# A change to a kernel

A Trainium2 kernel in raw Bass. Each change is traced through the code before it is run; then its result is given, and at the end why.

## The inputs

From the reference program:

~~~python
kernel_name = 'mk_flamingo_gated_d4_seqx_r8_5fb62d'
~~~

The reference program's inputs, by name, type and shape:

~~~text
x: float32 [4, 256, 256]
itok_BxS_13_99985: int32 [4, 256]
ctx_2048: float32 [4, 256, 256]
mask_Bx1xSxS_fk0: float32 [4, 1, 256, 256]
g_xattn: float32 [4]
g_ffn: float32 [4]
L0_ffn_gate_w: float32 [32, 256]
L0_ffn_Wg: float32 [32, 256, 96]
L0_ffn_Wu: float32 [32, 256, 96]
L0_ffn_Wd: float32 [32, 96, 256]
L0_ffn_cWg: float32 [16, 256, 128]
L0_ffn_cWu: float32 [16, 256, 128]
L0_ffn_cWd: float32 [16, 128, 256]
L1_xattn_Wq: float32 [256, 256]
L1_xattn_bq: float32 [256]
L1_xattn_Wkv: float32 [256, 512]
L1_xattn_bkv: float32 [512]
L1_xattn_Wp: float32 [256, 256]
L1_xattn_bp: float32 [256]
L1_ffn_gate_weight: float32 [128, 256]
L1_ffn_gate_up_proj: float32 [48, 192, 256]
L1_ffn_down_proj: float32 [48, 256, 96]
L1_ffn_old_to_new: int32 [128]
L2_xattn_Wq: float32 [256, 256]
L2_xattn_Wk: float32 [256, 256]
L2_xattn_Wv: float32 [256, 256]
L2_xattn_Wo: float32 [256, 256]
L2_xattn_gate: float32 [1, 32, 1, 1]
L2_ffn_gate_w: float32 [2, 256]
L2_ffn_w_gate: float32 [2, 1024, 256]
L2_ffn_w_up: float32 [2, 1024, 256]
L2_ffn_w_down: float32 [2, 256, 1024]
L3_ffn_w_gate: float32 [256, 8]
L3_ffn_w_gate_up: float32 [8, 256, 256]
L3_ffn_w_down: float32 [8, 128, 256]
L3_ffn_w_sh_gate_up: float32 [256, 1024]
L3_ffn_w_sh_down: float32 [512, 256]
~~~

## The kernel

This version passes the check below. Parts that the changes do not touch are left out, as marked.

~~~python
from contextlib import ExitStack
import numpy as np
import concourse.bass as bass
from concourse import mybir
F32 = mybir.dt.float32
F16 = mybir.dt.float16
I16 = mybir.dt.int16
I32 = mybir.dt.int32
ALU = mybir.AluOpType
ACT = mybir.ActivationFunctionType
AX = mybir.AxisListType
RMAX = bass.bass_isa.ReduceOp.max
P = 128
D = 256
KT = D // P
B, S = 4, 256
T = B * S
# ... lines 18 to 27 stand in the diff
RING = 4
# ... lines 29 to 39 stand in the diff
WS = 64.0
CS = 256.0
HS = 16.0
GS = 256.0
KS = 64.0
XW = 1.0 / (XS * WS)
# ... lines 46 to 75 left out
ADAPTER_VALUE_LAG = 10
ADAPTER_HEADS = (0, 2, 1, 3)
# ... lines 78 to 85 stand in the diff
            return ctx.enter_context(nc.sbuf_tensor(name, shape, dt))
        def sem(name):
            return ctx.enter_context(nc.semaphore(name))
        s2_all = ctx.enter_context(nc.psum_tensor("s2_all", [P, 6, 512], F32))
        bank = [s2_all[:, i, :] for i in range(6)]
# ... lines 91 to 95 left out
        xn = sb("xn", [P, NT, D])
        xt_hi = sb("xt_hi", [P, KT, T], F16)
        xt_lo = sb("xt_lo", [P, KT, T], F16)
        c_hi = sb("c_hi", [P, KT, T], F16)
        c_lo = sb("c_lo", [P, KT, T], F16)
# ... lines 101 to 104 left out
        w_in = sb("w_in", [P, RING, 3 * D])
        w_hi = sb("w_hi", [P, RING, 3 * D], F16)
        w_lo = sb("w_lo", [P, RING, 3 * D], F16)
        sel = sb("sel", [P, SEL_BLOCKS * P], F16)
        cwt = sb("cwt", [P, T], F16)
        ffbuf = sb("ffbuf", [P, 3 * T])
# ... lines 111 to 113 left out
        hid_hi = sb("hid_hi", [P, 2, HALF], F16)
        hid_lo = sb("hid_lo", [P, 2, HALF], F16)
        ident = sb("ident", [P, P])
        ident16 = sb("ident16", [P, P], F16)
        zeros16 = sb("zeros16", [P, HALF], F16)
        g_raw = sb("g_raw", [P, LAYERS])
        g_tanh = sb("g_tanh", [P, LAYERS])
# ... lines 121 to 127 left out
        ws_col = sb("ws_col", [P, 1])
        scratch = sb("scratch", [P, 3])
        weights = sb("weights", [P, NT, 64])
        wsplit = sb("wsplit", [P, NT, P], F16)
# ... lines 132 to 135 left out
        region = sb("region", [P, 6 * NT * D])
# ... lines 137 to 149 left out
        picks = region[:, o:o + NT * KEPT // 2].bitcast(F16).rearrange("p (t e) -> p t e", t=NT)
# ... lines 151 to 162 left out
        new_w = region[:, o:o + NT * KEPT].rearrange("p (t e) -> p t e", t=NT)
# ... lines 164 to 181 left out
        ag = sb("ag", [P, 16 * T], F16)
# ... lines 183 to 201 left out
        VC = L4_DIM + 1
# ... lines 203 to 205 left out
        ahl = region[:, 2 * R:2 * R + NT * NSPLIT * VC].bitcast(F16).rearrange("p (a t c) -> p a t c", a=2, t=NT)
        mask_sb = ffbuf[:, 0:2 * T].rearrange("p (b q k) -> p b q k", b=B, q=2)
        masked = ffbuf[:, 2 * T:3 * T].rearrange("p (s h k) -> p s h k", s=2, h=2)
        amax_f = small[:, 7, 8:16].rearrange("p (t h) -> p t h", t=2)
# ... lines 210 to 227 stand in the diff
        ln_std = sem("ln_std")
        ln_xn = sem("ln_xn")
# ... lines 230 to 232 left out
        w_land = [sem(f"w_land{j}") for j in range(RING)]
        w_split = sem("w_split")
        blk_done = sem("blk_done")
# ... lines 236 to 255 left out
        m_pick = sem("m_pick")
# ... lines 257 to 272 left out
        a4_ce = sem("a4_ce")
# ... lines 274 to 300 left out
        a4_alo = sem("a4_alo")
# ... lines 302 to 311 stand in the diff
        def n_split(k):
# ... lines 313 to 337 left out
        def _(sp):
# ... lines 339 to 357 left out
            def weight_blocks(it0, it1):
                with sp.Fori(it0, it1) as it:
                    for j in range(RING):
                        sp.wait_ge(w_split, it * RING + (j + 1 - RING))
                        sp.dma_start(w_in[:, j, :], w_blocks[bass.ds(it * RING + j, 1)].rearrange("a p n -> (a p) n")
                                     ).then_inc(w_land[j], 16)
# ... lines 364 to 389 left out
            def turn_probabilities4():
                for kind in (2, 1, 0):
                    turn_heads4(0, kind)
                for n in range(L4_ALL):
                    g, u = n // L4_UNITS, n % L4_UNITS
                    sp.wait_ge(a4_lo, n + 1)
                    if n >= P4T_BUFS:
                        sp.wait_ge(G[4, "pv"], n + 1 - P4T_BUFS)
                    sp.dma_start(p4_t[n % P4T_BUFS].rearrange("p (k q) -> p k q", k=NT), p4_hl[n % HL_BUFS],
                                 transpose=True).then_inc(p4_turned[n % HL_BUFS], 16)
                    if u % 4 == 2:
# ... lines 401 to 412 stand in the diff
        @block.gpsimd
        def _(pool):
            n_own = [0]
            def split(blk, j, l):
                used = (1 + PRODUCTS[l]) * D
                hi, lo, w = w_hi[:, j, 0:used], w_lo[:, j, 0:used], w_in[:, j, 0:used]
                nc.gpsimd.tensor_tensor(hi, w, ws_col[:, 0:1].broadcast_to([P, used]), ALU.mult).then_inc(s_g, 1)
                nc.gpsimd.tensor_scalar(w, w, WS, None, ALU.mult).then_inc(s_g, 1)
                pool.wait_ge(s_g, blk * 2 + 2)
                nc.gpsimd.tensor_tensor(lo, w, hi, ALU.subtract).then_inc(w_split, 1)
            def iteration(l, it, peeled):
                for j in range(RING):
                    pool.wait_ge(w_land[j], it * 16 + 16)
                    if not peeled:
                        pool.wait_ge(blk_done, (it - 1) * UNITS + (2 * j + 2))
                    split(it * RING + j, j, l)
            nc.gpsimd.memset(ws_col[:, :], WS).then_inc(s_gset, 1)
            pool.wait_ge(s_gset, 1)
            def ffn(l):
                first, blocks = FFN[l]
                it0, it1 = first // RING, (first + blocks) // RING
                if l == 0:
                    iteration(l, 0, True)
# ... lines 436 to 441 stand in the diff
                pool.wait_ge(a2_kv, 1)
                pool.wait_ge(a2_v16, 1)
                nc.gpsimd.memset(scratch[:, 2:3], 0.0).then_inc(G[2, "free"], 1)
                def stage(g, s, peeled):
# ... lines 446 to 449 left out
                    if not peeled:
                        pool.wait_ge(G[2, "pv"], g * L2_UNITS - L2_UNITS)
# ... lines 452 to 469 left out
            def attention4():
# ... lines 471 to 527 left out
                def adapter_maximum(m):
# ... lines 529 to 533 left out
                    pool.wait_ge(G[4, "chain"], m * 4 + 4)
# ... lines 535 to 537 left out
                    nc.gpsimd.tensor_scalar(amax_f.unsqueeze(3), src, -1.0 / AMAX, None, ALU.mult).then_inc(a4_piece, 1)
                    n_pieces[0] += 2
                    pool.wait_ge(a4_piece, n_pieces[0])
                    nc.gpsimd.tensor_tensor(dst[:, :, :, 25:26], amax_f.unsqueeze(3), dst[:, :, :, 24:25], ALU.subtract
# ... lines 542 to 551 stand in the diff
                n_pieces[0] += 6
                pool.wait_ge(a4_piece, n_pieces[0])
                for s in range(2):
# ... lines 555 to 564 stand in the diff
                pool.wait_ge(a4_ready, 2)
                for part in range(2):
                    stage_queries(0, part)
                for n in range(L4_ALL):
# ... lines 569 to 579 left out
                    if g + 2 < L4_GROUPS:
                        if u in (8, 9):
                            stage_keys(g + 2, 1, u - 8)
# ... lines 583 to 592 stand in the diff
                    pool.wait_ge(f6_wmax, 1)
                    nc.gpsimd.partition_all_reduce(cmax[:, 1, :], cmax[:, 0, :], P, RMAX).then_inc(f6_all, 1)
        @block.tensor
        def _(pe):
            def mm3(outp, pairs, first=True, last=True):
                steps = [(a, c) for a, b, c, d in pairs] + [(a, d) for a, b, c, d in pairs] + \
                        [(b, c) for a, b, c, d in pairs]
                for n, (lhs, rhs) in enumerate(steps):
                    m = nc.tensor.matmul(outp, lhs, rhs, start=(first and n == 0),
                                         stop=(last and n == len(steps) - 1), skip_group_check=True)
                return m
# ... lines 604 to 627 left out
            def turn_experts():
                pe.wait_ge(m_old, 1)
                for a in range(3):
                    for i in range(NT):
                        m = nc.tensor.transpose(bank16[4 + a][:, i * P:(i + 1) * P], old3[:, a, i, :], ident16[:, :])
                m.then_inc(m_oldt, 1)
# ... lines 634 to 649 left out
            def ffn(l):
                first, blocks = FFN[l]
                it0, it1 = first // RING, (first + blocks) // RING
                def gate_up(it, k, fresh):
                    s, h = k // 2, k % 2
                    if k % 2 == 0:
                        pe.wait_ge(w_split, it * RING + (k // 2 + 1))
                    if not fresh:
                        pe.wait_ge(s_hid, it * UNITS + (k - 1))
                    for a in range(PRODUCTS[l]):
                        pairs = [(w_hi[:, s, (2 * a + kk) * P:(2 * a + kk + 1) * P],
                                  w_lo[:, s, (2 * a + kk) * P:(2 * a + kk + 1) * P],
                                  xt_hi[:, kk, h * HALF:(h + 1) * HALF],
                                  xt_lo[:, kk, h * HALF:(h + 1) * HALF]) for kk in range(KT)]
                        m = mm3(bank[2 * h + a][:, :], pairs)
                    m.then_inc(s_gu, 1)
                def combine(it, k):
                    h = k % 2
                    pe.wait_ge(s_silu, it * UNITS + (k + 1))
                    c = it * (RING * P) + (k // 2 - first) * P
                    w = sel[:, c:c + P] if isinstance(c, int) else sel[:, bass.ds(c, P)]
                    nc.tensor.matmul(bank[2 * h + 2 - PRODUCTS[l]][:, :], w, cwt[:, h * HALF:(h + 1) * HALF],
                                     start=True, stop=True, skip_group_check=True).then_inc(s_cw, 1)
                def down(it, k):
                    s, h, d0 = k // 2, k % 2, PRODUCTS[l] * D
                    pe.wait_ge(s_hl, it * UNITS + (k + 1))
                    for t in range(4):
                        i = 4 * h + t
                        pair = (hid_hi[:, h, t * P:(t + 1) * P], hid_lo[:, h, t * P:(t + 1) * P],
                                w_hi[:, s, d0:d0 + D], w_lo[:, s, d0:d0 + D])
# ... lines 680 to 692 stand in the diff
                    nc.tensor.matmul(bank[b][:, :], zeros16[:, 0:P], zeros16[:, :], start=True, stop=True,
                                     skip_group_check=True)
# ... lines 695 to 706 left out
                iteration(it0, True, False)
                if it1 - it0 > 2:
                    with pe.Fori(it0 + 1, it1 - 1) as it:
# ... lines 710 to 715 stand in the diff
                def gate_up(n):
                    blk, h = first + n // 2, n % 2
                    s = blk % RING
                    if h == 0:
                        pe.wait_ge(w_split, blk + 1)
                    if n > 1:
                        pe.wait_ge(s_hid, 2 * first + n - 1)
                    for a in range(PRODUCTS[l]):
                        pairs = [(w_hi[:, s, (2 * a + kk) * P:(2 * a + kk + 1) * P],
                                  w_lo[:, s, (2 * a + kk) * P:(2 * a + kk + 1) * P],
                                  xt_hi[:, kk, h * HALF:(h + 1) * HALF],
                                  xt_lo[:, kk, h * HALF:(h + 1) * HALF]) for kk in range(KT)]
                        m = mm3(bank[2 * h + a][:, :], pairs)
                    m.then_inc(s_gu, 1)
                def down(n):
                    blk, h, d0 = first + n // 2, n % 2, PRODUCTS[l] * D
                    s = blk % RING
                    e, fresh, _ = expert_of(l, n // 2)
                    pe.wait_ge(s_hl, 2 * first + n + 1)
                    if fresh and e:
                        pe.wait_ge(s_acc, emptied(l, e - 1, h))
                    if n == 1 and l in ROUTER:
                        pe.wait_ge(s_lgr, {5: 1, 7: 2}[l])
                    for t in range(4):
                        i = 4 * h + t
                        pair = (hid_hi[:, h, t * P:(t + 1) * P], hid_lo[:, h, t * P:(t + 1) * P],
                                w_hi[:, s, d0:d0 + D], w_lo[:, s, d0:d0 + D])
                        m = mm3(bank[4 + i // 2][:, (i % 2) * D:(i % 2 + 1) * D], [pair], first=fresh and i % 2 == 0, last=False)
                    m.then_inc(blk_done, 1)
# ... lines 745 to 953 left out
            def fp8_gemm():
                for h in range(2):
# ... lines 956 to 963 left out
                    for i in range(4 * h, 4 * h + 4):
                        b = i // 2
                        for k in range(KT):
                            m = nc.tensor.matmul(bank[i][:, k * D:(k + 1) * D], xt_hi[:, k, i * P:(i + 1) * P],
                                                 cq6[:, k, b * D:(b + 1) * D], start=True, stop=True,
                                                 skip_group_check=True)
# ... lines 970 to 972 left out
            for l in range(NLAYERS):
                if l == 1:
# ... lines 975 to 986 stand in the diff
                    ffn_out(l)
# ... lines 988 to 994 left out
        def _(act):
# ... lines 996 to 1036 left out
            def ffn_out(l):
# ... lines 1038 to 1045 left out
                def hidden(n):
                    h = n % 2
                    act.wait_ge(s_hid, 2 * first + n + 1)
                    if n > 1:
                        act.wait_ge(blk_done, 2 * first + n - 1)
                    nc.scalar.activation(hid_hi[:, h, :], hid[:, h, :], ACT.Copy).then_inc(s_hh, 1)
                gate(0)
                if l == 5:
                    act.dma_start(ctx6.rearrange("p (k t) -> p k t", k=KT), ctxt).then_inc(f6_ctx, 16)
                for n in range(halves):
# ... lines 1056 to 1060 left out
                    if l == 0 and n < UNITS:
                        if n == 0:
# ... lines 1063 to 1068 stand in the diff
                    k, c = b // 2, slice((b % 2) * HALF, (b % 2 + 1) * HALF)
                    nc.scalar.activation(xt_hi[:, k, c], bank[b][:, :], ACT.Identity,
                                         scale=small[:, 3, 64 + k:65 + k] if l == 2 else CS).then_inc(G[l, "oh"], 1)
            def context4(n):
                for b in range(4):
                    act.wait_ge(a4_c, 4 * n + b + 1)
                    nc.scalar.activation((akn, avn)[n][:, 2 * b:2 * b + 2, :].rearrange("p t d -> p (t d)"), bank[b][:, :],
                                         ACT.Copy, scale=CW * (KS, 1.0)[n]).then_inc(a4_ce, 1)
            def context2():
                for b in range(4):
                    act.wait_ge(a2_k, b + 1)
                    nc.scalar.activation(kraw[:, 2 * b:2 * b + 2, :].rearrange("p t d -> p (t d)"), bank[b][:, :],
                                         ACT.Copy, scale=CW).then_inc(a2_ke, 1)
# ... lines 1082 to 1181 left out
            def selector_load(l):
                first, blocks = FFN[l]
                act.dma_start(sel[:, 0:blocks * P], k_sel[:, first * P:(first + blocks) * P]).then_inc(s_sel, 16)
            for l in range(NLAYERS):
                norm(l)
                if l == 0:
                    act.wait_ge(s_first, 16 * FIRST_LOADS)
                    nc.scalar.activation(g_tanh[:, :], g_raw[:, :], ACT.Tanh).then_inc(s_setup_act, 1)
                if l in SELECTED:
                    selector_load(l)
                if l == 3:
                    act.wait_ge(ln_xn, 3 * NT + 1)
                    act.dma_start(o2n_r, o2n_row.partition_broadcast(P)).then_inc(s_map, 16)
# ... lines 1195 to 1215 stand in the diff
                    ffn_out(l)
# ... lines 1217 to 1223 left out
        def _(dve):
            n_own = [0]
            def link(ins):
                n_own[0] += 1
                ins.then_inc(s_v, 1)
                dve.wait_ge(s_v, n_own[0])
            def measure(l, i0, i1):
                for i in range(i0, i1):
                    m = nc.vector.bn_stats(stats[:, i, :], x[:, i, :])
                if i1 == NT:
                    link(m)
# ... lines 1235 to 1265 left out
            def router(l, part):
# ... lines 1267 to 1272 left out
                if part == 0:
                    link(nc.vector.memset(logits[:, :, pad:pad + 8], BIG))
# ... lines 1275 to 1281 stand in the diff
                    link(nc.vector.tensor_copy(o2n_f, o2n_c))
                    link(nc.vector.tensor_scalar(o2n_map, iota, o2n_f, None, ALU.is_equal))
                if part == 1:
# ... lines 1285 to 1290 left out
                    if l in EXPERTS:
                        nc.vector.memset(scratch[:, 0:1], 0.0).then_inc(s_lgr, 1)
# ... lines 1293 to 1328 left out
                if part == 3 and l == 1:
                    pair = weights[:, :, 0:32].rearrange("p t (c g) -> p t c g", g=2)
                    link(nc.vector.tensor_tensor(weights[:, :, 32:48], pair[:, :, :, 0], pair[:, :, :, 1], ALU.add))
                    link(nc.vector.tensor_scalar(weights[:, :, 32:48], weights[:, :, 32:48], SMALL, None, ALU.mult))
            def map_experts():
                link(nc.vector.tensor_copy(old3[:, 0, :, :], expo[:, :, :]))
# ... lines 1335 to 1347 stand in the diff
                it0, it1 = first // RING, (first + blocks) // RING
                up = PRODUCTS[l] - 1
                link(nc.vector.tensor_copy(wsplit[:, :, 0:64], weights[:, :, :]))
                nc.vector.tensor_tensor(wsplit[:, :, 64:P], weights[:, :, :], wsplit[:, :, 0:64],
                                        ALU.subtract).then_inc(s_ws, 1)
# ... lines 1353 to 1620 left out
                                            t_o[:, 0:tiles], t_o[:, tiles:], ALU.add).then_inc(G[4, "free"], 1)
# ... lines 1622 to 1709 left out
            for l in range(NLAYERS):
                norm(l)
                if l in XT_ORDER:
# ... lines 1713 to 1723 stand in the diff
                    ffn_out(l)
# ... lines 1725 to 1731 left out
NLAYERS = 8
RUN_BLOCKS = max(f + n for l, (f, n) in FFN.items() if l < NLAYERS)
def selector():
    sel = np.zeros((P, BLOCKS * P), np.float16)
    def put(l, rows):
        c = FFN[l][0] * P + np.arange(len(rows))
# ... lines 1738 to 1745 stand in the diff
    emb = np.concatenate([fr, fr], -1)
    t = np.stack([np.cos(emb), np.sin(emb)]).astype(np.float32)
    return np.ascontiguousarray(t.reshape(2, 2, P, L4_DIM).transpose(2, 0, 1, 3))
def kernel(**inputs):
# ... lines 1750 to 1754 left out
    def blocks(gate, up, down):
        n = gate.shape[1] // P
        def cols(w):
            return w.reshape(KT, P, n, P).transpose(2, 1, 0, 3).reshape(n, P, D)
        down = down.reshape(n, P, D)
        return np.concatenate([cols(gate), down if up is None else cols(up), down], axis=2)
# ... lines 1761 to 1763 left out
    gup = a["L1_ffn_gate_up_proj"]
# ... lines 1765 to 1767 left out
    def flat_t(w):
        return w.reshape(-1, D).T
    w_blocks = np.concatenate([
# ... lines 1771 to 1782 stand in the diff
                                  a["L2_xattn_Wk"], a["L2_xattn_Wv"], a["L2_xattn_Wo"]], axis=1))
# ... lines 1784 to 1789 stand in the diff
        "ctxt": by_k(c.reshape(T, D).T),
        "tok_ids": a["itok_BxS_13_99985"].reshape(NT, P).T,
        "mask": a["mask_Bx1xSxS_fk0"].reshape(B, 2, P, S).transpose(2, 0, 1, 3),
# ... lines 1793 to 1798 left out
        "k_sel": selector(),
        "k_rope": rope_tables(),
        "k_ident": np.eye(P, dtype=np.float32),
# ... lines 1802 to 1807 stand in the diff
    for name, v in arrays.items():
        v = np.ascontiguousarray(v)
        feed[f"in_{name}"] = v
        args.append(nc.dram_tensor(f"in_{name}", v.shape, mybir.dt.from_np(v.dtype), kind="ExternalInput").ap())
# ... lines 1812 to 1816 left out
~~~

## The check

Each version is built for the chip and then run in the instruction-level simulator with its race detector on. The run must end, and the outputs must be finite and agree with the reference within bounds. A version can fail by a data race, a semaphore race, a deadlock, NaN or inf, wrong values, a read of memory that it has not written, or a refusal by the build. The simulator fills memory that was never written with NaN and refuses most reads of bytes that still belong to an earlier tile.

## Change 1, to the kernel above

~~~diff
--- before.py
+++ after.py
@@ -18,10 +18,9 @@
 NT = T // P
 HALF = 512
 LAYERS = 8
-FFN = {0: (0, 8), 1: (8, 40), 3: (48, 36), 5: (84, 16), 7: (100, 12)}
-FFN_ORDER = [0, 1, 3, 5, 7]
-BLOCKS = 112
-SELECTED = [1, 3]
+FFN = {0: (0, 8), 1: (8, 40), 5: (48, 16), 7: (64, 12)}
+BLOCKS = 76
+SELECTED = [1]
 SEL_BLOCKS = max(FFN[l][1] for l in SELECTED)
 EXPERTS = {0: [2] * 4, 5: [8] * 2, 7: [1] * 8 + [4]}
 ROUTED = {0: 4, 5: 2, 7: 8}
@@ -29,11 +28,19 @@
 UNITS = 2 * RING
 ATTN_LAYERS = [2, 4]
 XT_ORDER = [0, 1, 2, 3, 4, 5, 7]
-PRODUCTS = {0: 1, 1: 2, 3: 2, 5: 2, 7: 2}
+PRODUCTS = {0: 1, 1: 2, 5: 2, 7: 2}
 ROUTER = {1: (0, 32, 4), 3: (32, 128, 8), 5: (160, 2, 1), 7: (162, 8, 2)}
 ROUTER_COLS = 170
 KEPT = 48
 CAP = 96
+INTER3 = 96
+QUAD = 4
+QUADS = KEPT // QUAD
+CHUNKS = QUAD * CAP // P
+QS = QUAD * CAP
+EW = 2 * 2 * INTER3 + D
+DOWN_PIECES = (((0, 0, 96), (1, 96, 128)), ((1, 0, 64), (2, 64, 128)), ((2, 0, 32), (3, 32, 64), (3, 64, 128)))
+YS = 16.0
 SMALL = 0.05
 VOCAB_PER_EXPERT = 12500 // 4
 XS = 16.0
@@ -78,8 +85,8 @@
 AMAX = 256.0
 AW_COLS = {"l2q": 0, "l2k": 256, "l2v": 512, "l2p": 768, "l4q": 1024, "l4k": 1280, "l4v": 1536, "l4o": 1792}
 AWN = 2048
-def build(nc, w_blocks, w_router, w_attn, x_in, ctxt, tok_ids, mask, g_all, l2_bias_rows, l2_bias_v,
-          l4_gate, o2n_col, o2n_row, k_sel, k_rope, k_ident, k_ident16, k_tri, k_iota, out):
+def build(nc, w_blocks, w_experts, w_router, w_attn, x_in, ctxt, tok_ids, mask, g_all, l2_bias_rows, l2_bias_v,
+          l4_gate, o2n_col, o2n_row, k_sel, k_rope, k_ident, k_ident16, k_tri, k_iota, k_slot, k_pick, out):
     ctx = ExitStack()
     with ctx:
         def sb(name, shape, dt=F32):
@@ -210,18 +217,36 @@
         scales = small[:, 4:6, :].rearrange("p a (t h) -> p a t h", t=NT)
         scale_g = [small[:, 6, s * 64:(s + 1) * 64].rearrange("p (a t h) -> p a t h", a=2, t=NT)
                    for s in range(2)]
+        slot_no = sb("slot_no", [P, CAP])
+        pick3 = sb("pick3", [P, CHUNKS, 2])
+        w_slot = sb("w_slot", [P, 2, CHUNKS])
+        w_pair = sb("w_pair", [P, CHUNKS, 2])
+        g3 = sb("g3", [P, 1])
+        key3 = cwt[:, 0:2 * NT * KEPT].bitcast(F32).rearrange("p (t e) -> p t e", t=NT)
+        x16 = [c[:, :, :].rearrange("p k t -> p (k t)").rearrange("p (t d) -> p t d", t=NT) for c in (c_hi, c_lo)]
+        hot = [ag[:, 3 * b * T:3 * (b + 1) * T].rearrange("p (c t s) -> p c t s", c=CHUNKS, t=NT) for b in range(2)]
+        hot_t = [ag[:, (6 + 3 * b) * T:(9 + 3 * b) * T].rearrange("p (c t) -> p c t", c=CHUNKS) for b in range(2)]
+        xe = [ag[:, 12 * T + 4 * b * QS:12 * T + 4 * (b + 1) * QS].rearrange("p (a k s) -> p a k s", a=2, k=KT)
+              for b in range(2)]
+        silu3 = [ffbuf[0:INTER3, b * QS:(b + 1) * QS] for b in range(2)]
+        hid3 = [ffbuf[0:INTER3, (2 + b) * QS:(3 + b) * QS] for b in range(2)]
+        y16 = [ffbuf[:, 4 * QS + b * CHUNKS * D:4 * QS + (b + 1) * CHUNKS * D].bitcast(F16)
+               .rearrange("p (a c d) -> p a c d", a=2, c=CHUNKS) for b in range(2)]
+        we_odd = region[:, 0:QUAD * EW].bitcast(F16).rearrange("p (a j n) -> p a j n", a=2, j=QUAD)
+        def expert_weights(e):
+            j = e % QUAD
+            if e // QUAD % 2 == 0:
+                return w_hi[:, j, 0:EW], w_lo[:, j, 0:EW]
+            return we_odd[:, 0, j, :], we_odd[:, 1, j, :]
         block = ctx.enter_context(nc.Block())
         s_x = sem("s_x")
         s_first = sem("s_first")
         s_const = sem("s_const")
         s_map = sem("s_map")
-        s_l2in = sem("s_l2in")
-        s_l4in = sem("s_l4in")
         s_out = sem("s_out")
         s_setup = sem("s_setup")
         s_setup_act = sem("s_setup_act")
         s_v = sem("s_v")
-        s_a = sem("s_a")
         s_gset = sem("s_gset")
         s_g = sem("s_g")
         ln_var = sem("ln_var")
@@ -302,10 +327,35 @@
         a4_ahi = sem("a4_ahi")
         a4_apv = sem("a4_apv")
         p2_turned = [sem(f"p2_turned{j}") for j in range(P2_BUFS)]
+        s3_key = sem("s3_key")
+        s3_w = sem("s3_w")
+        s3_xh = sem("s3_xh")
+        s3_x = sem("s3_x")
+        s3_hot = sem("s3_hot")
+        s3_hot_t = [sem(f"s3_hot_t{b}") for b in range(2)]
+        s3_g = sem("s3_g")
+        s3_gh = sem("s3_gh")
+        s3_gl = sem("s3_gl")
+        s3_ws = sem("s3_ws")
+        s3_u = sem("s3_u")
+        s3_silu = sem("s3_silu")
+        s3_hid = sem("s3_hid")
+        s3_hh = sem("s3_hh")
+        s3_hl = sem("s3_hl")
+        s3_y = sem("s3_y")
+        s3_yh = sem("s3_yh")
+        s3_yl = sem("s3_yl")
+        s3_c = sem("s3_c")
+        s3_half = sem("s3_half")
+        we_land = [sem(f"we_land{j}") for j in range(QUAD)]
+        we_first = sem("we_first")
+        s_we = sem("s_we")
+        we_hi = sem("we_hi")
+        we_lo = sem("we_lo")
         G = {}
         for l in ATTN_LAYERS:
-            for name in ("staged", "pool", "tp", "te", "vals", "sums", "s", "nb", "exp", "pt", "ev_a", "ev_v", "pv", "free", "chain",
-                         "ot", "oh", "ol", "y"):
+            for name in ("sums", "s", "nb", "exp", "pv", "free", "chain", "ot", "oh", "ol", "y") + \
+                        (("staged", "pool", "tp", "te") if l == 2 else ()):
                 G[l, name] = sem(f"g{l}_{name}")
         def whole(k):
             return k % HPG == HPG - 1
@@ -401,12 +451,38 @@
                         turn_queries4(n // 4)
                     if g + 1 < L4_GROUPS and u in (1, 3, 5):
                         turn_heads4(g + 1, {1: 1, 3: 0, 5: 2}[u])
-            attn2_it, attn4_it = FFN[3][0] // RING + 1, FFN[5][0] // RING + 1
-            weight_blocks(1, attn2_it)
+            def expert_load(e):
+                j = e % QUAD
+                if e >= 2 * QUAD:
+                    sp.wait_ge(we_lo, e - 2 * QUAD + 1)
+                elif e >= QUAD:
+                    sp.wait_ge(we_first, j + 1)
+                else:
+                    sp.wait_ge(w_split, FFN[1][0] + FFN[1][1])
+                sp.dma_start(w_in[:, j, 0:EW], w_experts[e]).then_inc(we_land[j], 16)
+            def turn_chunks(q):
+                for c in range(CHUNKS):
+                    sp.wait_ge(s3_hot, q * CHUNKS + c + 1)
+                    if q > 1:
+                        sp.wait_ge(s3_c, q - 1)
+                    sp.dma_start(hot_t[q % 2][:, c, :].rearrange("p (k t) -> p k t", k=NT),
+                                 hot[q % 2][:, c, :, :].rearrange("p t s -> p (t s)"),
+                                 transpose=True).then_inc(s3_hot_t[q % 2], 16)
+            first5 = FFN[5][0] // RING
+            weight_blocks(1, first5)
+            for e in range(QUAD):
+                expert_load(e)
             turn_probabilities2()
-            weight_blocks(attn2_it, attn4_it)
+            for e in range(QUAD, 2 * QUAD):
+                expert_load(e)
+            for q in range(QUADS):
+                turn_chunks(q)
+                for e in range(QUAD * (q + 2), min(QUAD * (q + 3), KEPT)):
+                    expert_load(e)
+            sp.wait_ge(we_lo, KEPT - QUAD)
+            weight_blocks(first5, first5 + 1)
             turn_probabilities4()
-            weight_blocks(attn4_it, RUN_BLOCKS // RING)
+            weight_blocks(first5 + 1, RUN_BLOCKS // RING)
             sp.wait_ge(ln_var, LAYERS + 1)
             sp.dma_start(out, x[:, :, :]).then_inc(s_out, 16)
             sp.wait_ge(s_out, 16)
@@ -436,6 +512,17 @@
                     it0 = 1
                 with pool.Fori(it0, it1) as it:
                     iteration(l, it, False)
+            def experts3():
+                for e in range(QUAD):
+                    hi, lo = expert_weights(e)
+                    w = w_in[:, e, 0:EW]
+                    pool.wait_ge(we_land[e], 16)
+                    if e == 0:
+                        pool.wait_ge(blk_done, 2 * (FFN[1][0] + FFN[1][1]))
+                    nc.gpsimd.tensor_tensor(hi, w, ws_col[:, 0:1].broadcast_to([P, EW]), ALU.mult).then_inc(s_we, 1)
+                    nc.gpsimd.tensor_scalar(w, w, WS, None, ALU.mult).then_inc(s_we, 1)
+                    pool.wait_ge(s_we, 2 * e + 2)
+                    nc.gpsimd.tensor_tensor(lo, w, hi, ALU.subtract).then_inc(we_first, 1)
             def carry_wait(c):
                 nc.gpsimd.tensor_tensor(scratch[:, c:c + 1], ws_col[:, :], ws_col[:, :], ALU.mult)
             def attention2():
@@ -542,10 +629,14 @@
                                             ).then_inc(a4_amax, 1)
                 n_pieces = [0]
                 ones = L4_DIM
+                pool.wait_ge(a4_ce, 8)
+                pool.wait_ge(s3_w, 1)
                 for a_ in range(2):
                     nc.gpsimd.memset(v9[:, a_, :, :].rearrange("p t (h c) -> p (t h) c", c=VC)[:, :, ones:VC], VS * (1 - a_))
                     nc.gpsimd.memset(ahl[:, a_, :, :].rearrange("p t (h c) -> p (t h) c", c=VC)[:, :, ones:VC], 1.0 - a_)
                 nc.gpsimd.memset(av_w[:, :, :].rearrange("p t (g c) -> p (t g) c", c=VC)[:, :, ones:VC], 1.0)
+                adapter_values()
+                pool.wait_ge(s3_c, QUADS)
                 for s in range(2):
                     for kind in range(3):
                         nc.gpsimd.memset(staging[kind][s][:, :, :, 24:32], 0.0).then_inc(a4_piece, 1)
@@ -555,10 +646,8 @@
                     nc.gpsimd.memset(staging[2][s][:, :, :, 24:26], AMAX).then_inc(a4_piece, 1)
                 n_pieces[0] += 2
                 pool.wait_ge(a4_piece, n_pieces[0])
-                pool.wait_ge(a4_ce, 8)
                 for part in range(2):
                     stage_keys(0, 2, part)
-                adapter_values()
                 pool.wait_ge(a4_ready, 1)
                 for part in range(2):
                     stage_keys(0, 1, part)
@@ -583,10 +672,14 @@
                         if u in (12, 13):
                             stage_keys(g + 2, 2, u - 12)
             for l in range(NLAYERS):
+                if l == 5:
+                    pool.wait_ge(s3_y, QUADS * CHUNKS)
                 if l in FFN:
                     ffn(l)
                 if l == 2:
                     attention2()
+                if l == 3:
+                    experts3()
                 if l == 4:
                     attention4()
                 if l == 0:
@@ -680,13 +773,8 @@
                         m = mm3(bank[4 + i // 2][:, (i % 2) * D:(i % 2 + 1) * D], [pair], first=False, last=False)
                     m.then_inc(blk_done, 1)
                 gate_up(it0, 0, True)
-                if l == 3:
-                    turn_experts()
-                    gate_up(it0, 1, True)
-                    map_experts()
                 transpose_weights(l)
-                if l != 3:
-                    gate_up(it0, 1, True)
+                gate_up(it0, 1, True)
                 pe.wait_ge(s_sel, 16 * (SELECTED.index(l) + 1))
                 pe.wait_ge(s_cwt, SELECTED.index(l) + 1)
                 for b in range(4, 8):
@@ -710,6 +798,97 @@
                         iteration(it, False, False)
                 iteration(it1 - 1, False, True)
                 down(it1 - 1, UNITS - 1)
+            def experts3():
+                turn_experts()
+                map_experts()
+                pe.wait_ge(s3_key, 1)
+                for b in range(4, 8):
+                    nc.tensor.matmul(bank[b][:, :], zeros16[:, 0:P], zeros16[:, :], start=True, stop=True,
+                                     skip_group_check=True)
+                pe.wait_ge(s3_x, 1)
+                pe.wait_ge(s3_w, 1)
+                def gather(q):
+                    v = hot[q % 2]
+                    if q:
+                        pe.wait_ge(s3_ws, q)
+                    for k in range(KT):
+                        if q:
+                            pe.wait_ge(s3_gl, 2 * (q - 1) + k + 1)
+                        if k == 0:
+                            pe.wait_ge(s3_hot, CHUNKS * (q + 1))
+                        for i in range(NT):
+                            for a in range(2):
+                                m = nc.tensor.matmul(bank[2 + k][:, 0:QS], x16[a][:, i, k * P:(k + 1) * P], v[:, :, i, :],
+                                                     start=(i + a == 0), stop=(i + a == NT), skip_group_check=True)
+                        if k == 0:
+                            for c in range(CHUNKS):
+                                e = QUAD * q + c
+                                for i in range(NT):
+                                    w = wsplit[:, i, :].rearrange("p (a e) -> p a e", a=2)[:, :, e:e + 2]
+                                    m = nc.tensor.matmul(bank[2][:, QS + 4 * c:QS + 4 * c + 4], v[:, c, i, :], w,
+                                                         start=False, stop=(i == NT - 1), skip_group_check=True)
+                        m.then_inc(s3_g, 1)
+                def gate_up(q):
+                    pe.wait_ge(s3_gl, 2 * q + 2)
+                    if q:
+                        pe.wait_ge(s3_yl, CHUNKS * q)
+                        pe.wait_ge(we_lo, QUAD * q)
+                    else:
+                        pe.wait_ge(we_first, QUAD)
+                    for a in range(2):
+                        for j in range(QUAD):
+                            hi, lo = expert_weights(QUAD * q + j)
+                            sl = slice(j * CAP, (j + 1) * CAP)
+                            pairs = []
+                            for k in range(KT):
+                                c = slice((2 * k + a) * INTER3, (2 * k + a + 1) * INTER3)
+                                pairs.append((hi[:, c], lo[:, c], xe[q % 2][:, 0, k, sl], xe[q % 2][:, 1, k, sl]))
+                            m = mm3(bank[a][0:INTER3, sl], pairs)
+                    m.then_inc(s3_u, 1)
+                def down(q):
+                    pe.wait_ge(s3_hl, q + 1)
+                    for c in range(CHUNKS):
+                        for j, s0, s1 in DOWN_PIECES[c]:
+                            hi, lo = expert_weights(QUAD * q + j)
+                            sl = slice(c * P + s0, c * P + s1)
+                            pair = (hid_hi[0:INTER3, q % 2, sl], hid_lo[0:INTER3, q % 2, sl],
+                                    hi[0:INTER3, EW - D:EW], lo[0:INTER3, EW - D:EW])
+                            m = mm3(bank[c // 2][s0:s1, (c % 2) * D:(c % 2 + 1) * D], [pair])
+                        m.then_inc(s3_y, 1)
+                def add_tile(q, c, i):
+                    for a in range(2):
+                        m = nc.tensor.matmul(bank[4 + i // 2][:, (i % 2) * D:(i % 2 + 1) * D],
+                                             hot_t[q % 2][:, c, i * P:(i + 1) * P], y16[q % 2][:, a, c, :],
+                                             start=False, stop=False, skip_group_check=True)
+                    return m
+                def chunk_ready(q, c):
+                    pe.wait_ge(s3_yl, CHUNKS * q + c + 1)
+                    pe.wait_ge(s3_hot_t[q % 2], 16 * CHUNKS * (q // 2 + 1))
+                def combine(q):
+                    for c in range(CHUNKS):
+                        chunk_ready(q, c)
+                        for i in range(NT):
+                            m = add_tile(q, c, i)
+                    m.then_inc(s3_c, 1)
+                def combine_last(q):
+                    for c in range(CHUNKS):
+                        chunk_ready(q, c)
+                    for h in range(2):
+                        for i in range(4 * h, 4 * h + 4):
+                            for c in range(CHUNKS):
+                                m = add_tile(q, c, i)
+                        m.then_inc(s3_half, 1)
+                    nc.tensor.matmul(bank[0][:, 0:1], zeros16[:, 0:P], zeros16[:, 0:1], start=True, stop=True,
+                                     skip_group_check=True).then_inc(s3_c, 1)
+                gather(0)
+                for q in range(QUADS):
+                    gate_up(q)
+                    if q + 1 < QUADS:
+                        gather(q + 1)
+                    down(q)
+                    if q:
+                        combine(q - 1)
+                combine_last(QUADS - 1)
             def ffn_out(l):
                 first, blocks = FFN[l]
                 halves = 2 * blocks
@@ -975,12 +1154,13 @@
                     pe.wait_ge(s_setup, 1 + len(resident))
                 if l in XT_ORDER:
                     transpose_xn(l)
-                if l in SELECTED:
+                if l in SELECTED or l == 3:
                     router(l)
                 if l == 1:
                     context2()
                 if l == 3:
                     context4()
+                    experts3()
                 if l in SELECTED:
                     ffn(l)
                 if l in EXPERTS:
@@ -1063,6 +1243,43 @@
                             act.wait_ge(s_const, 16 * LOADS)
                         src, hi, lo, scale = resident_part(n)
                         nc.scalar.activation(hi, src, ACT.Copy, scale=scale).then_inc(s_setup_act, 1)
+            def tokens3():
+                act.wait_ge(ln_xn, 4 * NT)
+                nc.scalar.activation(x16[0], xn[:, :, :], ACT.Copy, scale=XS).then_inc(s3_xh, 1)
+            def experts3():
+                def gather_high(q):
+                    for k in range(KT):
+                        act.wait_ge(s3_g, 2 * q + k + 1)
+                        if q > 1:
+                            act.wait_ge(s3_u, q - 1)
+                        nc.scalar.activation(xe[q % 2][:, 0, k, :], bank[2 + k][:, 0:QS], ACT.Copy).then_inc(s3_gh, 1)
+                def weights_high(q):
+                    for e in range(QUAD * q, QUAD * (q + 1)):
+                        act.wait_ge(we_land[e % QUAD], 16 * (q + 1))
+                        if q > 1:
+                            act.wait_ge(s3_y, CHUNKS * (q - 1))
+                        nc.scalar.activation(expert_weights(e)[0], w_in[:, e % QUAD, 0:EW], ACT.Copy, scale=WS
+                                             ).then_inc(we_hi, 1)
+                gather_high(0)
+                for q in range(QUADS):
+                    act.wait_ge(s3_u, q + 1)
+                    if q > 1:
+                        act.wait_ge(s3_hid, q - 1)
+                    nc.scalar.activation(silu3[q % 2], bank[0][0:INTER3, 0:QS], ACT.Silu, scale=XW).then_inc(s3_silu, 1)
+                    act.wait_ge(s3_hid, q + 1)
+                    if q > 1:
+                        act.wait_ge(s3_y, CHUNKS * (q - 1))
+                    nc.scalar.activation(hid_hi[0:INTER3, q % 2, 0:QS], hid3[q % 2], ACT.Copy).then_inc(s3_hh, 1)
+                    if q + 1 < QUADS:
+                        weights_high(q + 1)
+                        gather_high(q + 1)
+                    for c in range(CHUNKS):
+                        act.wait_ge(s3_y, CHUNKS * q + c + 1)
+                        act.wait_ge(s3_ws, q + 1)
+                        if q > 1:
+                            act.wait_ge(s3_c, q - 1)
+                        nc.scalar.activation(y16[q % 2][:, 0, c, :], bank[c // 2][:, (c % 2) * D:(c % 2 + 1) * D], ACT.Copy,
+                                             scale=w_slot[:, q % 2, c:c + 1]).then_inc(s3_yh, 1)
             def output_projection(l):
                 for b in range(4):
                     act.wait_ge(G[l, "ot"], b + 1)
@@ -1195,21 +1412,25 @@
                     act.dma_start(o2n_c, o2n_col).then_inc(s_map, 16)
                     act.dma_start(iota, k_iota.partition_broadcast(P)).then_inc(s_map, 16)
                     act.dma_start(tri, k_tri).then_inc(s_map, 16)
+                    act.dma_start(slot_no[:, :], k_slot.partition_broadcast(P)).then_inc(s_map, 16)
+                    act.dma_start(pick3[:, :, :], k_pick).then_inc(s_map, 16)
                 if l in XT_ORDER:
                     transpose_xn(l)
                 if l == 3:
                     nc.scalar.activation(gate4[:, :], gate4[:, :], ACT.Tanh).then_inc(a4_gate, 1)
                     context4(0)
-                if l in SELECTED:
+                if l in SELECTED or l == 3:
                     router(l)
                 if l == 1:
                     context2()
                 if l == 3:
                     context4(1)
+                    tokens3()
                     act.wait_ge(m_oldt, 1)
                     for a in range(3):
                         m = nc.scalar.activation(old3t[:, a, :], bank16[4 + a], ACT.Copy)
                     m.then_inc(m_oldc, 1)
+                    experts3()
                 if l in SELECTED:
                     ffn(l)
                 if l in EXPERTS:
@@ -1275,7 +1496,7 @@
                     if pad > ne:
                         link(nc.vector.memset(logits[:, :, ne:pad], -BIG))
                 if part == 0 and l == 3:
-                    dve.wait_ge(s_map, 64)
+                    dve.wait_ge(s_map, 16 * 6)
                     link(nc.vector.tensor_copy(drop, o2n_r))
                     link(nc.vector.tensor_scalar(keep, drop, -1.0, None, ALU.not_equal))
                     link(nc.vector.tensor_scalar(drop, keep, -1.0, BIG, ALU.add, ALU.mult))
@@ -1335,13 +1556,88 @@
                 nc.vector.tensor_tensor(old3[:, 1, :, :], expo[:, :, :], old3[:, 0, :, :], ALU.subtract)
                 link(nc.vector.tensor_copy(old3[:, 2, :, :], replaced[:, :, 0:P]))
                 nc.vector.memset(small[:, 7, 0:1], 0.0).then_inc(m_old, 1)
+                nc.vector.tensor_scalar(g3[:, :], g_tanh[:, 3:4], 1.0 / YS, None, ALU.mult)
+                dve.wait_ge(s3_xh, 1)
+                nc.vector.scalar_tensor_tensor(out=x16[1], in0=xn[:, :, :], scalar=XS, in1=x16[0], op0=ALU.mult,
+                                               op1=ALU.subtract).then_inc(s3_x, 1)
                 dve.wait_ge(m_new, 1)
                 nc.vector.tensor_copy(picks, bank[4][:, 0:NT * KEPT].rearrange("p (t e) -> p t e", t=NT)).then_inc(m_pick, 1)
                 link(nc.vector.tensor_copy(new_w, bank[7][:, 0:NT * KEPT].rearrange("p (t e) -> p t e", t=NT)))
                 dve.wait_ge(m_cum, 1)
-                link(nc.vector.scalar_tensor_tensor(out=weights[:, :, 0:KEPT],
-                                                    in0=bank[5][:, 0:NT * KEPT].rearrange("p (t e) -> p t e", t=NT),
-                                                    scalar=float(CAP), in1=new_w, op0=ALU.is_le, op1=ALU.mult))
+                dve.wait_ge(m_pick, 1)
+                link(nc.vector.tensor_tensor(key3, picks, bank[5][:, 0:NT * KEPT].rearrange("p (t e) -> p t e", t=NT),
+                                             ALU.mult))
+                nc.vector.memset(scratch[:, 0:1], 0.0).then_inc(s3_key, 1)
+            def experts3():
+                def gather_low(q):
+                    for k in range(KT):
+                        dve.wait_ge(s3_gh, 2 * q + k + 1)
+                        nc.vector.tensor_tensor(xe[q % 2][:, 1, k, :], bank[2 + k][:, 0:QS], xe[q % 2][:, 0, k, :],
+                                                ALU.subtract).then_inc(s3_gl, 1)
+                        if k == 0:
+                            slot_weights(q)
+                def slot_weights(q):
+                    w = bank[2][:, QS:QS + 4 * CHUNKS].rearrange("p (c a e) -> p c a e", c=CHUNKS, a=2)
+                    link(nc.vector.tensor_tensor(w_pair[:, :, :], w[:, :, 0, :], pick3[:, :, :], ALU.mult))
+                    link(nc.vector.tensor_reduce(w_slot[:, q % 2, :], w_pair[:, :, :], AX.X, ALU.add))
+                    link(nc.vector.tensor_tensor(w_pair[:, :, :], w[:, :, 1, :], pick3[:, :, :], ALU.mult))
+                    for e in range(2):
+                        ins = nc.vector.tensor_tensor(w_slot[:, q % 2, :], w_slot[:, q % 2, :], w_pair[:, :, e], ALU.add)
+                        if e == 0:
+                            link(ins)
+                    ins.then_inc(s3_ws, 1)
+                def weights_low(q):
+                    for e in range(QUAD * q, QUAD * (q + 1)):
+                        hi, lo = expert_weights(e)
+                        dve.wait_ge(we_hi, e - QUAD + 1)
+                        nc.vector.scalar_tensor_tensor(out=lo, in0=w_in[:, e % QUAD, 0:EW], scalar=WS, in1=hi, op0=ALU.mult,
+                                                       op1=ALU.subtract).then_inc(we_lo, 1)
+                def one_hot(q):
+                    if q > 1:
+                        dve.wait_ge(s3_g, 2 * (q - 1))
+                        dve.wait_ge(s3_hot_t[q % 2], 16 * CHUNKS * (q // 2))
+                    for c in range(CHUNKS):
+                        split_at = CAP - 32 * c
+                        for e, s0, s1, n0 in ((c, 0, split_at, 32 * c), (c + 1, split_at, P, 0)):
+                            n = s1 - s0
+                            m = nc.vector.tensor_tensor(
+                                hot[q % 2][:, c, :, s0:s1],
+                                key3[:, :, QUAD * q + e:QUAD * q + e + 1].broadcast_to([P, NT, n]),
+                                slot_no[:, n0:n0 + n].unsqueeze(1).broadcast_to([P, NT, n]), ALU.is_equal)
+                        m.then_inc(s3_hot, 1)
+                one_hot(0)
+                link(nc.vector.tensor_copy(wsplit[:, :, 0:KEPT], new_w))
+                nc.vector.tensor_tensor(wsplit[:, :, 64:64 + KEPT], new_w, wsplit[:, :, 0:KEPT],
+                                        ALU.subtract).then_inc(s3_w, 1)
+                one_hot(1)
+                gather_low(0)
+                for q in range(QUADS):
+                    dve.wait_ge(s3_silu, q + 1)
+                    if q > 1:
+                        dve.wait_ge(s3_hh, q - 1)
+                    nc.vector.scalar_tensor_tensor(out=hid3[q % 2], in0=bank[1][0:INTER3, 0:QS], scalar=XW * HS,
+                                                   in1=silu3[q % 2], op0=ALU.mult, op1=ALU.mult).then_inc(s3_hid, 1)
+                    dve.wait_ge(s3_hh, q + 1)
+                    nc.vector.tensor_tensor(hid_lo[0:INTER3, q % 2, 0:QS], hid3[q % 2], hid_hi[0:INTER3, q % 2, 0:QS],
+                                            ALU.subtract).then_inc(s3_hl, 1)
+                    if q + 1 < QUADS:
+                        weights_low(q + 1)
+                        gather_low(q + 1)
+                    for c in range(CHUNKS):
+                        dve.wait_ge(s3_yh, CHUNKS * q + c + 1)
+                        nc.vector.scalar_tensor_tensor(out=y16[q % 2][:, 1, c, :], in0=bank[c // 2][:, (c % 2) * D:(c % 2 + 1) * D],
+                                                       scalar=w_slot[:, q % 2, c:c + 1], in1=y16[q % 2][:, 0, c, :],
+                                                       op0=ALU.mult, op1=ALU.subtract).then_inc(s3_yl, 1)
+                    if q + 2 < QUADS:
+                        one_hot(q + 2)
+                for h in range(2):
+                    dve.wait_ge(s3_half, h + 1)
+                    for b in (2 * h, 2 * h + 1):
+                        xb = x[:, 2 * b:2 * b + 2, :].rearrange("p t d -> p (t d)")
+                        m = nc.vector.scalar_tensor_tensor(out=xb, in0=bank[4 + b][:, :], scalar=g3[:, 0:1],
+                                                           in1=xb, op0=ALU.mult, op1=ALU.add)
+                    link(m)
+                    measure(4, 4 * h, 4 * h + 4)
             def ffn(l):
                 f = SELECTED.index(l)
                 first, blocks = FFN[l]
@@ -1713,11 +2009,12 @@
                     transpose_xn(l)
                 if l in ROUTER:
                     router(l, 0)
-                if l in SELECTED:
+                if l in SELECTED or l == 3:
                     for part in (1, 2, 3):
                         router(l, part)
                 if l == 3:
                     map_experts()
+                    experts3()
                 if l in SELECTED:
                     ffn(l)
                 if l in EXPERTS:
@@ -1738,8 +2035,11 @@
         sel[rows, c] = 1.0
         sel[64 + rows, c] = 1.0
     put(1, np.concatenate([np.arange(32 * 96) // 96, 32 + np.arange(16 * P) // P]))
-    put(3, np.arange(KEPT * 96) // 96)
     return sel
+def slot_experts():
+    s, c = np.arange(P)[:, None], np.arange(CHUNKS)[None, :]
+    second = s >= CAP - 32 * c
+    return np.stack([~second, second], axis=2).astype(np.float32) * np.float32(YS / (HS * WS * GS))
 def rope_tables():
     inv = 1.0 / 10000.0 ** (np.arange(0, L4_DIM, 2, dtype=np.float32) / L4_DIM)
     fr = np.outer(np.arange(S, dtype=np.float32), inv)
@@ -1771,12 +2071,15 @@
         blocks(c_fd, None, c_down),
         blocks(flat(a["L0_ffn_Wg"]), flat(a["L0_ffn_Wu"]), a["L0_ffn_Wd"].reshape(-1, D)),
         blocks(flat(a["L0_ffn_cWg"]), flat(a["L0_ffn_cWu"]), a["L0_ffn_cWd"].reshape(-1, D)),
-        blocks(flat_t(gup[:, :96]), flat_t(gup[:, 96:]), a["L1_ffn_down_proj"].transpose(0, 2, 1).reshape(-1, D)),
         blocks(flat_t(a["L2_ffn_w_gate"]), flat_t(a["L2_ffn_w_up"]), a["L2_ffn_w_down"].transpose(0, 2, 1).reshape(-1, D)),
         blocks(flat(a["L3_ffn_w_gate_up"][:, :, :P]), flat(a["L3_ffn_w_gate_up"][:, :, P:]),
                a["L3_ffn_w_down"].reshape(-1, D)),
         blocks(shg[:, :512], shg[:, 512:], a["L3_ffn_w_sh_down"]),
     ])
+    w_experts = np.zeros((KEPT, P, EW), np.float32)
+    w_experts[:, :, 0:EW - D] = (gup.reshape(KEPT, 2, INTER3, KT, P).transpose(0, 4, 3, 1, 2)
+                                 .reshape(KEPT, P, EW - D))
+    w_experts[:, 0:INTER3, EW - D:] = a["L1_ffn_down_proj"].transpose(0, 2, 1)
     w_router = by_k(np.concatenate([a["L0_ffn_gate_w"].T, a["L1_ffn_gate_weight"].T, a["L2_ffn_gate_w"].T,
                                     a["L3_ffn_w_gate"]], axis=1))
     w_attn = by_k(np.concatenate([a["L1_xattn_Wq"], a["L1_xattn_Wkv"], a["L1_xattn_Wp"], a["L2_xattn_Wq"],
@@ -1784,6 +2087,7 @@
     bkv = a["L1_xattn_bkv"]
     arrays = {
         "w_blocks": w_blocks,
+        "w_experts": w_experts,
         "w_router": w_router,
         "w_attn": w_attn,
         "x_in": a["x"].reshape(NT, P, D).transpose(1, 0, 2),
@@ -1802,6 +2106,8 @@
         "k_ident16": np.eye(P, dtype=np.float16),
         "k_tri": np.concatenate([np.triu(np.ones((P, P))), np.ones((P, P))], axis=1).astype(np.float16),
         "k_iota": np.arange(KEPT, dtype=np.float32),
+        "k_slot": np.arange(1, CAP + 1, dtype=np.float32),
+        "k_pick": slot_experts(),
     }
     nc = _bacc.Bacc("TRN2", target_bir_lowering=False, num_devices=1)
     feed, args = {}, []
~~~

### Trace

1. Hunks in order.
   - Constants: layer 3 leaves `FFN`; 5 becomes (48,16), 7 becomes (64,12); `FFN_ORDER` goes. CHUNKS=3, QS=384, EW=640, QUADS=12.
   - `build`: new inputs; tiles `slot_no`, `pick3`, `w_slot`, `w_pair`, `g3`; aliases in `cwt`, `c_hi/c_lo`, `ag`, `ffbuf`, `region`.
   - Semaphores: `s_l2in`, `s_l4in`, `s_a` and some `G` names go; `s3_*` and `we_*` arrive.
   - SP: expert loads into `w_in`, transposes of `hot`.
   - Pool: `experts3` splits quad 0; `attention4` is reordered; layer 5 waits on `s3_y`.
   - PE: `ffn` loses its l==3 branches; new `experts3` uses banks 0-7.
   - ACT: `tokens3`, `experts3`, two more map loads. DVE: `key3`, `experts3`, and the `s_map` wait becomes 96.
   - Host: `w_experts`, `k_slot`, `k_pick`; layer 3 blocks and selector go.

2. Sizes. `we_odd` is 2560 fp32, or 5120 F16 = 2*4*640. `key3` takes 768 F16 of the 1024 in `cwt`. `hot` and `hot_t` fill 0..12T of `ag`; `xe` ends at 12288+3072=15360 of 16384. `y16` ends at 1536+1536=3072=3T, exactly the end of `ffbuf`. New tiles take about 460 bytes per partition.

3. Are removed names still used? `FFN_ORDER`, `s_a` and the dropped `G` keys have no printed use left. The left-out lines decide the rest. Semaphores grow by 29-15=14; the old total is not printed.

4. Block counters. Layer 1 ends at block 48. `weight_blocks(1, 12)` loads its 12 iterations, with iteration 0 loaded before. Layer 5 starts at it=12: pool waits for `w_land[j]` 208, which is 13 loads of 16. SP waits for `w_split` 45..48 for that load, met by 48, and for `we_lo` 44, so `w_in` is free. RUN_BLOCKS=76 gives 19 iterations.

5. Expert loads. e=0..3 wait for `w_split` 48. e=4..7 wait for `we_first` j+1, after pool's last read of that slot. e=8 waits for `we_lo` 1, the low part of e=4 in slot 0. e=47 waits for `we_lo` 40, which is e=43, the same slot. Each `we_land[j]` has one DMA in flight. ACT waits for 16*(q+1), the right count for q=1 and q=11.

6. Weight slots. `weights_high(2)` waits for `s3_y` 3, so `down(0)` has finished with `w_hi`. `weights_high(1)` writes `we_odd` over `region`; it follows `s3_hid` 1, issued after the `new_w` reads that precede `s3_w`. What pool writes in `region` through `adapter_values` is left out.

7. Are the new layer 3 tokens safe in `c_hi`? `tokens3` follows `context4(1)`, whose last wait is `a4_c` 8, so PE has read the context. DVE writes `c_lo` after `s3_xh`. `act.wait_ge(ln_xn, 4 * NT)` covers `xn`. `s_map` 96 equals six loads of 16.

8. One-hot, by hand. c=0: expert 0 on slots 0:96, expert 1 on 96:128. c=1: expert 1 positions 32..95 on 0:64, expert 2 on 64:128. c=2: expert 2 positions 64..95 on 0:32, expert 3 on 32:128. `slot_experts` and `DOWN_PIECES` use the same boundaries. Key 0 matches no slot in 1..96, and keys above 96 drop.

9. Gather. For bank 2 the start at i=0,a=0 clears the bits. The weight columns 384..395 use start=False: each is overwritten at i=0, then accumulated. For q=1, k=0 waits for `s3_ws` 1 and `s3_gl` 1, k=1 for `s3_gl` 2. For q=11 the values are 11, 21 and 22. Both banks were read out before.

10. Transposes. For q=2, SP waits for `s3_c` 1, so `combine(0)` has left `hot_t[0]`. PE waits for 48*(q//2+1), a full count of three DMAs, and no later DMA on that semaphore is issued before that combine ends. DVE rewrites `hot[0]` after `s3_g` 2 and 48. At q=11 the need is 48*6=288, the sixth odd turn.

11. Deadlock. PE order is gate_up(q), gather(q+1), down(q), combine(q-1). ACT and DVE both do gather(q+1) before the y part of q. `one_hot(q+1)` is issued at the end of trip q-1. SP's load of quad q+1 follows turn(q-1), with `we_lo` for quad q coming in trip q-1. No cycle appears.

12. Hidden values. `silu3` waits for `s3_hid` q-1, `hid3` for `s3_hh` q-1, `hid_hi` for `s3_y` 3(q-1). Weight columns (2k+a)*96 match the host transpose. The 1/(HS*WS*GS)*YS in `k_pick` and 1/YS in `g3` cancel as intended. Each DVE operation has at most one PSUM input.

13. Now the y readout, banks first. `down` writes `bank[c // 2]` at columns (c%2)*256: chunks 0 and 1 both lie in bank 0, chunk 2 in bank 1. The increment `m.then_inc(s3_y, 1)` is inside the chunk loop. For q=0, `s3_y` reaches 1 after chunk 0, and PE issues chunk 1 at once: rows 0:64 and 64:128 of bank 0, columns 256:512. No wait stands between the two chunks.

14. What does ACT wait for? `act.wait_ge(s3_y, CHUNKS * q + c + 1)` is 1 for c=0; `s3_ws` 1 already holds. It then reads `bank[0][:, 0:256]` over 128 partitions. That read and PE's chunk 1 write touch the same bank and quadrants with nothing ordering them. The bytes are disjoint, but PSUM page "PSUM bank collisions raise a hardware error" of the Trainium skill says disjoint columns of one bank × quadrant still collide.

15. The same place has a second pair. After chunk 0, `s3_yh` 1 releases DVE to read columns 0:256 of bank 0, while ACT, given `s3_y` 2, reads columns 256:512 of bank 0. The skill's PSUM page counts read against read as a collision too. This recurs on all twelve trips. Elsewhere the changed code separates by bank: `s3_half` comes after banks 4,5 and then 6,7, and ACT leaves bank 2 before DVE reads it.

16. End. `combine_last` raises `s3_half` per pair of banks, and DVE updates x from those banks only. The final one-column matmul into bank 0 follows `s3_yl` 36, so all y reads are done. Layer 5 on pool waits for `s3_y` 36. These places are ordered.

17. Weighing. Arithmetic, counts, aliases and liveness hold on the printed lines. The unseen `region` layout and unseen uses of removed names are open. The one printed fault is the unordered sharing of bank 0 between PE, ACT and DVE, first met at q=0, c=0, and present on every trip. It would not change bytes under a purely address-based comparison, so a pass remains possible. The forecast is a PSUM bank conflict reported as a data race.

Verdict before the run: it fails with a data race (chance of passing: 46 in 100).

### Result

The version failed with a data race.

~~~text
PsumBankConflict: PSUM bank conflict (core 0): Activation READ(s2_all) and the earlier PE WRITE(s2_all) both use PSUM bank 0, partitions 0-31, and nothing orders them: the earlier instruction is PE instruction #4357 and engine Activation is only synchronized with PE instructions through #4354.
Prior Instruction I-6053 :  PE Matmult out=[dt.float32@s2_all_set+256:[[3072, 64], [1, 256]]] in=[dt.float16@w_hi_set+1152:[[3072, 96], [1, 256]], dt.float16@hid_lo_set+128:[[1024, 96], [1, 64]]] start_tensor_calc=False stop_tensor_calc=True tile_size=(128, 64) tile_position=(0, 0) 
Current Instruction I-14983 : ACT Activation wait:S[s3_ws]>=1 out=[dt.float16@ffbuf_set+3072:[[6144, 128], [1, 256]]] in=[dt.float32@s2_all_set:[[3072, 128], [1, 256]], 0, dt.float32@w_slot_set:[[6, 128], [1, 1]], 0] func=ActivationFunctionType.Copy  update:S[s3_yh]++1
~~~

## Trying a fix

Steps 14 and 15 found this fault: Activation's READ of columns 0:256 and PE instruction #4357, the WRITE at s2_all_set+256, share bank 0. Both chunks must be written before Activation reads, and both Activation reads done before DVE's first, with both counts at two.

~~~diff
--- before.py
+++ after.py
@@ -1275,5 +1275,5 @@
                         gather_high(q + 1)
                     for c in range(CHUNKS):
-                        act.wait_ge(s3_y, CHUNKS * q + c + 1)
+                        act.wait_ge(s3_y, CHUNKS * q + max(c + 1, 2))
                         act.wait_ge(s3_ws, q + 1)
                         if q > 1:
@@ -1625,5 +1625,5 @@
                         gather_low(q + 1)
                     for c in range(CHUNKS):
-                        dve.wait_ge(s3_yh, CHUNKS * q + c + 1)
+                        dve.wait_ge(s3_yh, CHUNKS * q + max(c + 1, 2))
                         nc.vector.scalar_tensor_tensor(out=y16[q % 2][:, 1, c, :], in0=bank[c // 2][:, (c % 2) * D:(c % 2 + 1) * D],
                                                        scalar=w_slot[:, q % 2, c:c + 1], in1=y16[q % 2][:, 0, c, :],
~~~

With s3_y at 3q+2 PE has left bank 0 and only chunk 2 in bank 1 remains. With s3_yh at 3q+2 ACT has left bank 0, while its third read uses bank 1. PE issues all three chunks without waiting for y readers, and ACT's second read needs nothing from DVE, so no cycle arises. Aliases in region and the later attention4 order rest on left-out lines and could hide a second fault; the rest traces clean. Chance of passing: 70 in 100.

The patched version passed the check.

The run confirms that the two raised counts clear the check; each was not tested alone, and the patched version was not run on a chip. ACT's second read does need something from DVE, the count `s3_ws` q+1, but DVE raises it in `slot_weights(q)`, ahead of its y part of the trip, so no cycle arises. The patch cures the fault with added order only inside the y readout. It gives up ACT's chunk 0 read beside PE's chunk 1 write, and DVE's chunk 0 read beside ACT's chunk 1 read. Placement and tile order stay, and no other printed place needs mending.

## Why change 1 failed

The deciding rule is on the Trainium skill's page "PSUM — Partial Sum Buffer": engines are kept apart per bank × quadrant, not per byte. Before the change, layer 3's `down` accumulated into banks 4 to 7, and no printed reader took a bank chunk by chunk.

A chip would be harmed where the accesses overlap in time. That page gives `PSUM_COLLISION`, status 1004 and wrong read data, disjoint columns included. The chip was not run.

The trace in hindsight. The forecast was right. Steps 13 and 14 decided it, with the same engines, bank and first trip as the message.

Step 4 is false: "loads its 12 iterations". `weight_blocks(1, 12)` covers 11, and iteration 0 makes 12.

The result settles the doubt in step 17 about an address-based comparison. Step 15's second pair, DVE's chunk 0 read against ACT's chunk 1 read, is not named by the message. The patched version orders it as well. Steps 3 and 6 left points to unprinted lines. The patched version shows that those stopped no simulator run.

To carry over. When a change puts several result pieces in one PSUM bank and signals each piece separately, check that any two accesses by different engines to the same 32-partition quadrant of that bank are ordered, in either order, even at disjoint columns and even when both are reads.
